# Filler matmuls on the tensor engine ahead of the edge-aggregation matmuls in the pipelined graph-attention loop

A Trainium2 kernel in raw Bass, reviewed for correctness before it was run.

## The reference

~~~python
import numpy as np
import jax
import jax.numpy as jnp
def _softmax(x, axis=-1):
    return jax.nn.softmax(x, axis=axis)
def _gelu(x):
    return jax.nn.gelu(x, approximate=True)
def _silu(x):
    return jax.nn.silu(x)
def _sigmoid(x):
    return jax.nn.sigmoid(x)
def _layernorm(x, axis=-1, eps=1e-05):
    m = jnp.mean(x, axis=axis, keepdims=True)
    v = jnp.var(x, axis=axis, keepdims=True)
    return (x - m) / jnp.sqrt(v + eps)
def _scatter_add(tgt, idx, src, axis=0):
    return tgt.at[idx].add(src)
def _segment_sum(src, seg, n):
    return jax.ops.segment_sum(src, seg, n)
kernel_name = 'mk_gnn_ffn_d1_gnn_r8_b2c252'
def setup_inputs(seed: int=0):
    np.random.seed(seed)
    _w = jnp.asarray
    def _rec_inputs():
        import jax
        import jax.numpy as jnp
        _gk = jax.random.key(seed)
        x = -0.0003713 + 1 * jax.random.normal(jax.random.fold_in(_gk, 1), (6250, 256), jnp.float32)
        src = jax.random.randint(jax.random.fold_in(_gk, 2), (200000,), 0, 6250, jnp.int32)
        dst = jnp.minimum((6250 * jax.random.uniform(jax.random.fold_in(_gk, 3), (200000,)) ** 2.0).astype(jnp.int32), 49999)
        _o = jnp.argsort(dst, stable=True)
        src = src[_o]
        dst = dst[_o]
        return (x, src, dst)
    x, src, dst = _rec_inputs()
    def _L0_gnn_setup():
        import jax, jax.numpy as jnp
        import numpy as np
        N_NODES = 6250
        N_EDGES = 100000
        IN_DIM = 256
        HEADS = 4
        HEAD_DIM = 64
        NEG_SLOPE = 0.2
        EPS = 1e-16
        key = jax.random.key(seed)
        k1, k2, k3, k4, k5 = jax.random.split(key, 5)
        x = jax.random.normal(k1, (N_NODES, IN_DIM), dtype=jnp.float32)
        edge_index = jax.random.randint(k2, (2, N_EDGES), 0, N_NODES, dtype=jnp.int64)
        W = jax.random.normal(k3, (IN_DIM, HEADS * HEAD_DIM), dtype=jnp.float32) * (1.0 / np.sqrt(IN_DIM))
        att_src = jax.random.normal(k4, (HEADS, HEAD_DIM), dtype=jnp.float32) * 0.1
        att_dst = jax.random.normal(k5, (HEADS, HEAD_DIM), dtype=jnp.float32) * 0.1
        bias = jnp.zeros((HEADS * HEAD_DIM,), dtype=jnp.float32)
        return {'x': x, 'edge_index': edge_index, 'W': W, 'att_src': att_src, 'att_dst': att_dst, 'bias': bias}
    _L0_gnn_all = _L0_gnn_setup()
    _L0_gnn_in = {k: v for k, v in _L0_gnn_all.items() if k in ('W', 'att_src', 'att_dst', 'bias')}
    del _L0_gnn_all
    def _L0_ffn_setup():
        import jax, jax.numpy as jnp
        import numpy as np
        E, D, H, TOP_K = (6, 256, 256, 2)
        ROUTER_H = D // 2
        key = jax.random.key(seed)
        ks = jax.random.split(key, 12)
        s = 1.0 / np.sqrt(D)
        sh = 1.0 / np.sqrt(H)
        sr = 1.0 / np.sqrt(ROUTER_H)
        return {'features': jax.random.normal(ks[0], (8, 512, D), dtype=jnp.float32), 'router_w1': jax.random.uniform(ks[1], (D, ROUTER_H), jnp.float32, -s, s), 'router_b1': jnp.zeros((ROUTER_H,), jnp.float32), 'router_w2': jax.random.uniform(ks[2], (ROUTER_H, E), jnp.float32, -sr, sr), 'router_b2': jnp.zeros((E,), jnp.float32), 'expert_w1': jax.random.uniform(ks[3], (E, D, H), jnp.float32, -s, s), 'expert_b1': jnp.zeros((E, H), jnp.float32), 'expert_w2': jax.random.uniform(ks[4], (E, H, H), jnp.float32, -sh, sh), 'expert_b2': jnp.zeros((E, H), jnp.float32), 'expert_w3': jax.random.uniform(ks[5], (E, H, D), jnp.float32, -sh, sh), 'expert_b3': jnp.zeros((E, D), jnp.float32)}
    _L0_ffn_all = _L0_ffn_setup()
    _L0_ffn_in = {k: v for k, v in _L0_ffn_all.items() if k in ('router_w1', 'router_b1', 'router_w2', 'router_b2', 'expert_w1', 'expert_b1', 'expert_w2', 'expert_b2', 'expert_w3', 'expert_b3')}
    del _L0_ffn_all
    return {'x': x, 'src': src, 'dst': dst, 'L0_gnn_W': _L0_gnn_in['W'], 'L0_gnn_att_src': _L0_gnn_in['att_src'], 'L0_gnn_att_dst': _L0_gnn_in['att_dst'], 'L0_gnn_bias': _L0_gnn_in['bias'], 'L0_ffn_router_w1': _L0_ffn_in['router_w1'], 'L0_ffn_router_b1': _L0_ffn_in['router_b1'], 'L0_ffn_router_w2': _L0_ffn_in['router_w2'], 'L0_ffn_router_b2': _L0_ffn_in['router_b2'], 'L0_ffn_expert_w1': _L0_ffn_in['expert_w1'], 'L0_ffn_expert_b1': _L0_ffn_in['expert_b1'], 'L0_ffn_expert_w2': _L0_ffn_in['expert_w2'], 'L0_ffn_expert_b2': _L0_ffn_in['expert_b2'], 'L0_ffn_expert_w3': _L0_ffn_in['expert_w3'], 'L0_ffn_expert_b3': _L0_ffn_in['expert_b3']}
def reference(x, src, dst, L0_gnn_W, L0_gnn_att_src, L0_gnn_att_dst, L0_gnn_bias, L0_ffn_router_w1, L0_ffn_router_b1, L0_ffn_router_w2, L0_ffn_router_b2, L0_ffn_expert_w1, L0_ffn_expert_b1, L0_ffn_expert_w2, L0_ffn_expert_b2, L0_ffn_expert_w3, L0_ffn_expert_b3):
    import jax
    import jax.numpy as jnp
    def _L0_gnn_ref(x, edge_index, W, att_src, att_dst, bias):
        import jax, jax.numpy as jnp
        import numpy as np
        N_NODES = 6250
        N_EDGES = 100000
        IN_DIM = 256
        HEADS = 4
        HEAD_DIM = 64
        NEG_SLOPE = 0.2
        EPS = 1e-16
        N = x.shape[0]
        loops = jnp.arange(N, dtype=edge_index.dtype)
        src = jnp.concatenate([edge_index[0], loops])
        dst = jnp.concatenate([edge_index[1], loops])
        h = (x @ W).reshape(N, HEADS, HEAD_DIM)
        alpha_s = jnp.einsum('nhc,hc->nh', h, att_src)
        alpha_d = jnp.einsum('nhc,hc->nh', h, att_dst)
        e = alpha_s[src] + alpha_d[dst]
        e = jax.nn.leaky_relu(e, negative_slope=NEG_SLOPE)
        m = jax.ops.segment_max(e, dst, num_segments=N)
        ex = jnp.exp(e - m[dst])
        s = jax.ops.segment_sum(ex, dst, num_segments=N)
        alpha = ex / (s[dst] + EPS)
        msg = h[src] * alpha[:, :, None]
        out = jax.ops.segment_sum(msg, dst, num_segments=N)
        return out.reshape(N, HEADS * HEAD_DIM) + bias
    def _L0_ffn_ref(features, router_w1, router_b1, router_w2, router_b2, expert_w1, expert_b1, expert_w2, expert_b2, expert_w3, expert_b3):
        import jax, jax.numpy as jnp
        import numpy as np
        E, D, H, TOP_K = (6, 256, 256, 2)
        ROUTER_H = D // 2
        rh = jax.nn.relu(features @ router_w1 + router_b1)
        expert_logits = jax.nn.softmax(rh @ router_w2 + router_b2, axis=-1)
        top_w, top_i = jax.lax.top_k(expert_logits, TOP_K)
        routing_weights = jax.nn.softmax(top_w, axis=-1)
        h1 = jax.nn.relu(jnp.einsum('bsd,edh->bseh', features, expert_w1) + expert_b1)
        h2 = jax.nn.relu(jnp.einsum('bseh,ehf->bsef', h1, expert_w2) + expert_b2)
        expert_out = jnp.einsum('bsef,efo->bseo', h2, expert_w3) + expert_b3
        sel = jnp.take_along_axis(expert_out, top_i[:, :, :, None], axis=2)
        combined = jnp.sum(sel * routing_weights[..., None], axis=2)
        return combined
    edge_index = jnp.stack([src, dst])
    x = x + _L0_gnn_ref(_layernorm(x, axis=-1), edge_index, L0_gnn_W, L0_gnn_att_src, L0_gnn_att_dst, L0_gnn_bias)
    x = x + _L0_ffn_ref(_layernorm(x, axis=-1)[None], L0_ffn_router_w1, L0_ffn_router_b1, L0_ffn_router_w2, L0_ffn_router_b2, L0_ffn_expert_w1, L0_ffn_expert_b1, L0_ffn_expert_w2, L0_ffn_expert_b2, L0_ffn_expert_w3, L0_ffn_expert_b3)[0]
    return x
_drawn_inputs = setup_inputs
def setup_inputs(seed=0):
    import zlib
    import numpy as np
    out = dict(_drawn_inputs(seed))
    spreads = {'L0_gnn_bias': (0.0, 0.1),
     'L0_ffn_router_b1': (0.0, 0.1),
     'L0_ffn_router_b2': (0.0, 0.1),
     'L0_ffn_expert_b1': (0.0, 0.706),
     'L0_ffn_expert_b2': (0.0, 0.299),
     'L0_ffn_expert_b3': (0.0, 0.1)}
    factors = {}
    for name, (base, spread) in spreads.items():
        noise = np.random.default_rng([zlib.crc32(name.encode()), seed]).standard_normal(out[name].shape)
        drawn = base * np.exp(spread * noise) if base else spread * noise
        out[name] = jnp.asarray(drawn.astype(out[name].dtype))
    for name, factor in factors.items():
        out[name] = (out[name] * factor).astype(out[name].dtype)
    return out
~~~

## The kernel before

This version passed the check below.

Parts that the change does not touch are left out, as marked.

~~~python
from contextlib import ExitStack
import concourse.bass as bass
from concourse import mybir
N_NODES, DIM, N_EDGES = 6250, 256, 200000
HEADS, HEAD_DIM = 4, 64
EXPERTS, ROUTER_H = 6, 128
SLOPE, LN_EPS, SUM_EPS = 0.2, 1e-5, 1e-16
P = 128
NW = -(-N_NODES // P)
LAST_ROWS = N_NODES - (NW - 1) * P
TILES = 4
GE = TILES * P
NG = -(-N_EDGES // GE)
UNROLL = 6
STEPS = -(-(NG + NW - 1) // UNROLL) * UNROLL
CHUNKS = 4
assert STEPS <= CHUNKS * P and NG <= CHUNKS * P
HC = HEAD_DIM + 1
ROW = HEADS * HC
BIG = 1.0e30
CAP = 1.0e18
PAD_DST = 1 << 20
BW = 7
NB = NW // BW
BN = BW * P
HALF = BN // 2
def block_parts(has_next):
    order = []
    for e in range(EXPERTS):
        if has_next and e >= 2:
            order.append((("sum", "norm", "turn", "route")[e - 2], None))
        if has_next or e + 1 < EXPERTS:
            order.append(("h1", e + 1))
        order.append(("h2", e))
        if e:
            order.append(("out", e - 1))
    return order + [("out", EXPERTS - 1)]
def gnn_moe_program(nc, x, src, dst, gat_w, att_src, att_dst, gat_bias, r_w1, r_b1, r_w2, r_b2,
                    e_w1, e_b1, e_w2, e_b2, e_w3, e_b3, out):
    f32, i32, bf16 = mybir.dt.float32, mybir.dt.int32, mybir.dt.bfloat16
    ALU, ACT, AX = mybir.AluOpType, mybir.ActivationFunctionType, mybir.AxisListType
    src_pad = nc.dram_tensor("src_pad", [NG + 1, GE], i32, kind="Internal").ap()
    dst_pad = nc.dram_tensor("dst_pad", [NG + 1, GE], i32, kind="Internal").ap()
    node_rows = nc.dram_tensor("node_rows", [NW * P, ROW], f32, kind="Internal").ap()
    flag_rows = nc.dram_tensor("flag_rows", [CHUNKS * P, TILES, HEADS, P], f32, kind="Internal").ap()
    window_list = nc.dram_tensor("window_list", [CHUNKS * P], i32, kind="Internal").ap()
    with ExitStack() as ctx:
        def sb(name, cols, dt=f32, parts=P):
            return ctx.enter_context(nc.sbuf_tensor(name, [parts, cols], dt))
        def sem(name):
            return ctx.enter_context(nc.semaphore(name))
        def sems(name, n):
            return [sem(f"{name}{i}") for i in range(n)]
        acc = sb("acc", NW * ROW)
        state = sb("state", NW * 8)
        parts3 = sb("parts3", NW * 24, bf16)
        ident = sb("ident", P)
        ident_b = sb("ident_b", P, bf16)
        iota_b = sb("iota_b", P, bf16)
        waug = sb("waug", 2 * (ROW + HEADS))
        ew1, ew2, ew3 = (sb(f"ew{i}", EXPERTS * 2 * 256) for i in (1, 2, 3))
        eb1, eb2 = (sb(f"eb{i}", EXPERTS * 2) for i in (1, 2))
        eb3 = sb("eb3", EXPERTS * DIM)
        rw1, rb1, rw2, rb2 = sb("rw1", 2 * ROUTER_H), sb("rb1", 1), sb("rw2", EXPERTS), sb("rb2", EXPERTS)
        gbias = sb("gbias", DIM)
        eps = sb("eps", 1)
        arena = sb("arena", UNROLL * (TILES * ROW + 2 * TILES * P))
        rows_at, oh_at = 0, UNROLL * TILES * ROW
        ohb_at = oh_at + UNROLL * TILES * P
        oht_at = ohb_at + UNROLL * TILES * P // 2
        column_data = sb("column_data", 3 * CHUNKS * P * TILES)
        columns = column_data[:, :].rearrange("p (s c) -> p s c", c=3 * TILES)
        flag_ring = sb("flag_ring", UNROLL * P, parts=16)
        scan_ring = sb("scan_ring", UNROLL * P, parts=16)
        idx_ring = sb("idx_ring", UNROLL * TILES, i32)
        col_ring = sb("col_ring", UNROLL * 2 * TILES)
        seg_ring = sb("seg_ring", UNROLL * 16, bf16)
        part_ring = sb("part_ring", UNROLL * 24, bf16)
        top = sb("top", HEADS)
        top_e = sb("top_e", HEADS)
        top_l = sb("top_l", HEADS)
        fall = sb("fall", UNROLL * HEADS)
        keep = sb("keep", UNROLL * HEADS)
        zsum = sb("zsum", 16)
        zlr = sb("zlr", 16)
        zexp = sb("zexp", UNROLL * 16)
        wexp = sb("wexp", UNROLL * 16)
        windows = sb("windows", CHUNKS * P, i32, parts=1)
        def rows(u):
            return arena[:, rows_at + u * TILES * ROW:rows_at + (u + 1) * TILES * ROW]
        def onehot32(u):
            return arena[:, oh_at + u * TILES * P:oh_at + (u + 1) * TILES * P]
        def onehot(u):
            return arena[:, ohb_at + u * TILES * P // 2:ohb_at + (u + 1) * TILES * P // 2].bitcast(bf16)
        def onehot_t(u):
            return arena[:, oht_at + u * TILES * P // 2:oht_at + (u + 1) * TILES * P // 2].bitcast(bf16)
        dst_i = arena[:, 0:2048].bitcast(i32)
        src_i = arena[:, 2048:4096].bitcast(i32)
        rel_q = arena[:, 4096:6144]
        change = arena[:, 6144:8192 + 4]
        end_q = arena[:, 8200:10248]
        src_f = arena[:, 10248:12296]
        before = column_data[:, 0:2048]
        iota_step = column_data[:, 2048:2560]
        tri = column_data[:, 2560:2688]
        ones = column_data[:, 2688:2816]
        small = sb("small", 96)
        step_no = small[:, 0:4]
        width = small[:, 4:12].rearrange("p (c two) -> p c two", two=2)
        shifted = small[:, 12:16]
        cum = small[:, 16:20]
        found = small[:, 20:28]
        win_f = small[:, 28:32]
        neg_w = small[:, 32:36]
        prev_f = small[:, 36:44]
        ints = sb("ints", 40, i32)
        prev_first, prev_last = ints[:, 0:4], ints[:, 4:8]
        prev_first_w, prev_last_w = ints[:, 8:12], ints[:, 12:16]
        group_no, win_i, first_w = ints[:, 16:20], ints[:, 20:24], ints[:, 24:28]
        pads = sb("pads", 2 * GE, i32, parts=1)
        xn0 = [arena[:, 4096 + i * BW * DIM:4096 + (i + 1) * BW * DIM] for i in (0, 1)]
        xnt0 = arena[:, 7680:8192]
        attb, att_prod = arena[:, 8192:8704], arena[:, 8704:8960]
        least = sb("least", 24)
        ad_rest = sb("ad_rest", 2 * NW * HEADS)
        ynt = [arena[:, i * 2 * BN:(i + 1) * 2 * BN] for i in (0, 1)]
        h1t = [arena[:, (2 + i) * 2 * BN:(3 + i) * 2 * BN] for i in (0, 1)]
        h2t = [arena[:, (4 + i) * 2 * BN:(5 + i) * 2 * BN] for i in (0, 1)]
        xblk = [column_data[:, i * BW * DIM:(i + 1) * BW * DIM] for i in (0, 1)]
        y = [sb(f"y{i}", BW * DIM) for i in (0, 1)]
        yn = column_data[:, 2 * BW * DIM:3 * BW * DIM]
        rht = arena[:, 12 * BN:13 * BN]
        stats3 = sb("stats3", BW * 6)
        mv3 = [sb(f"mv3_{i}", BW * 2) for i in (0, 1)]
        std = [sb(f"std{i}", BW) for i in (0, 1)]
        rstd = [sb(f"rstd{i}", BW) for i in (0, 1)]
        rsum28 = sb("rsum28", BW * HEADS)
        gate = [sb(f"gate{i}", BW * EXPERTS) for i in (0, 1)]
        rt = sb("rt", 12 * BW * EXPERTS)
        rev = sb("rev", BW * EXPERTS)
        bank = [ctx.enter_context(nc.psum_tensor(f"bank{i}", [P, 512], f32)) for i in range(8)]
        gat_in, bounds_ready = sem("gat_in"), sem("bounds_ready")
        weights_in, xblk_in = sem("weights_in"), sems("xblk_in", 2)
        consts = sem("consts")
        const_step = sem("const_step")
        dve_link, act_prep = sem("dve_link"), sem("act_prep")
        pads_set = sem("pads_set")
        edges_copied, bounds_in = sem("edges_copied"), sem("bounds_in")
        cum_ps, before_set, found_ps, groups_set = sem("cum_ps"), sem("before_set"), sem("found_ps"), sem("groups_set")
        group_rows_in = sem("group_rows_in")
        sched_set, flags_out, windows_out, windows_in = sem("sched_set"), sem("flags_out"), sem("windows_out"), sem("windows_in")
        col_ps, col_copied = sem("col_ps"), sem("col_copied")
        x_in = sems("x_in", 2)
        p1_stats, p1_var, p1_std, p1_rstd, p1_xn = (sem(f"p1_{n}") for n in ("stats", "var", "std", "rstd", "xn"))
        p1_xt_ps, p1_xt, p1_h, p1_acc, p1_ad = (sem(f"p1_{n}") for n in ("xt_ps", "xt", "h", "acc", "ad"))
        least_turn, least_ps, least_row, least_all = sem("least_turn"), sem("least_ps"), sem("least_row"), sem("least_all")
        shifted_set, self_fall, self_weight = sem("shifted_set"), sem("self_fall"), sem("self_weight")
        node_rows_out, waug_set, init_set = sem("node_rows_out"), sem("waug_set"), sem("init_set")
        idx_ready = sem("idx_ready")
        rows_in = sems("rows_in", UNROLL)
        flags_in = sems("flags_in", UNROLL)
        (cols_set, onehot_set, onehot32_set, oht_ps, oht_set, score_ps, scanned, scan_ps, seg_set, px_ps, parts_set,
         top_set, tope_set, lr_set, newmax_set, fall_set, keep_set, max_stored, ex_ps, zsum_set, zlr_set,
         z_set, wexp_set, w_set, msg_set, agg_ps, scaled, added) = (
            sem(n) for n in ("cols_set onehot_set onehot32_set oht_ps oht_set score_ps scanned scan_ps seg_set px_ps "
# ... lines 166 to 175 left out
        N_BOUNDS = 8
        N_WEIGHTS = 4 + 3 * EXPERTS + 3 + 1
# ... lines 178 to 265 left out
        def _(pool):
            pool.memset(pads[0:1, 0:GE], 0).then_inc(pads_set, 1)
            pool.memset(pads[0:1, GE:2 * GE], PAD_DST).then_inc(pads_set, 1)
            pool.memset(ident[:, :], 0.0).then_inc(const_step, 1)
            pool.memset(ident_b[:, :], 0.0).then_inc(const_step, 1)
            pool.memset(tri, 1.0).then_inc(const_step, 1)
            pool.wait_ge(const_step, 3)
            for m in (ident, ident_b):
                pool.affine_select(out=m[:, :], in_=m[:, :], compare_op=ALU.not_equal, fill=1.0,
                                   base=0, pattern=[[-1, P]], channel_multiplier=1).then_inc(consts, 1)
            pool.affine_select(out=tri, in_=tri, compare_op=ALU.is_ge, fill=0.0,
                               base=0, pattern=[[1, P]], channel_multiplier=-1).then_inc(consts, 1)
            pool.iota(iota_b[:, :], [[1, P]], base=0, channel_multiplier=0,
                      allow_small_or_imprecise_dtypes=True).then_inc(consts, 1)
            pool.iota(iota_step, [[1, CHUNKS * P]], base=1, channel_multiplier=0,
                      allow_small_or_imprecise_dtypes=True).then_inc(consts, 1)
            pool.iota(step_no, [[P, CHUNKS]], base=1, channel_multiplier=1,
                      allow_small_or_imprecise_dtypes=True).then_inc(consts, 1)
            pool.iota(rev[:, :], [[0, BW], [-1, EXPERTS]], base=EXPERTS, channel_multiplier=0,
                      allow_small_or_imprecise_dtypes=True).then_inc(consts, 1)
            pool.memset(ones, 1.0).then_inc(consts, 1)
            pool.memset(eps[:, :], LN_EPS).then_inc(consts, 1)
# ... lines 288 to 301 left out
            with pool.Fori(1, STEPS // UNROLL) as it:
                for u in range(UNROLL):
                    pool.wait_ge(idx_ready, it * UNROLL + (u + 1))
                    pool.wait_ge(agg_ps, it * UNROLL + (u - UNROLL + 1))
                    pool.nop(nofuse=True)
                    gather(u)
        FIRST_IT, LAST_IT = 2, STEPS // UNROLL - 1
        def iterate(eng, body):
            for k in range(-1, FIRST_IT * UNROLL):
                body(k // UNROLL, k % UNROLL, lambda off: 0 <= k + off < STEPS)
            with eng.Fori(FIRST_IT, LAST_IT) as it:
                for u in range(UNROLL):
                    body(it, u, lambda off: True)
            for k in range(LAST_IT * UNROLL, STEPS + 2):
                body(k // UNROLL, k % UNROLL, lambda off: 0 <= k + off < STEPS)
        def iterate_blocks(eng, run):
            with eng.Fori(0, NB // 2) as it:
                for par in range(2):
                    run(it * 2 + par, par, True)
            run(NB - 1, (NB - 1) % 2, False)
        @block.scalar
        def _(act):
# ... lines 324 to 359 left out
            def act_iter(it, u, on):
# ... lines 361 to 365 left out
                if on(-2):
                    u2 = (u - 2) % UNROLL
                    w = seen[u2] if u >= 3 else window_of(it + (u - 2) // UNROLL, u2)
                    act.wait_ge(keep_set, k - 1)
                    if on(-3):
                        act.wait_ge(added, k - 2)
                    act.nop(nofuse=True)
                    for h in range(HEADS):
                        part = acc[:, bass.ds(w * ROW + h * HC, HC)]
                        last = act.activation(part, part, ACT.Copy, scale=keep[:, u2 * HEADS + h:u2 * HEADS + h + 1])
                    last.then_inc(scaled, 1)
                if on(3):
                    it3, u3 = it + (u + 3) // UNROLL, (u + 3) % UNROLL
                    if not isinstance(it3, int) or it3 > 0:
                        act.wait_ge(rows_in[u3], it3 * (16 * TILES))
                        act.nop(nofuse=True)
                    stage_columns(it3, u3)
                if on(-1):
                    act.wait_ge(z_set, k)
                    act.activation(wexp[:, v * 16:v * 16 + 16], zexp[:, v * 16:v * 16 + 16], ACT.Exp).then_inc(wexp_set, 1)
                if on(1):
                    n = (u + 1) % UNROLL
                    act.wait_ge(onehot_set, k + 2)
                    act.activation(onehot32(n), onehot(n), ACT.Copy).then_inc(onehot32_set, 1)
                    act.wait_ge(oht_ps, k + 2)
                    act.activation(onehot_t(n), bank[n % 2][:, :].bitcast(bf16)[:, 0:TILES * P], ACT.Copy).then_inc(oht_set, 1)
                    w = seen[n] = window_of(it + (u + 1) // UNROLL, n)
                    act.activation(part_ring[:, n * 24:(n + 1) * 24], parts3[:, bass.ds(w * 24, 24)], ACT.Copy).then_inc(parts_set, 1)
            iterate(act, act_iter)
            act.wait_ge(weights_in, 16 * N_WEIGHTS)
            act.wait_ge(added, STEPS)
            def front_act(b, par, piece):
                if piece == "norm":
                    act.wait_ge(p3_var, (b + 1) * BW)
                    act.activation(std[par][:, :].unsqueeze(2), mv3[par][:, :].rearrange("p (t two) -> p t two", two=2)[:, :, 1:2],
                                   ACT.Sqrt, bias=eps[:, 0:1]).then_inc(p3_std, 1)
                elif piece == "turn":
                    for g in range(4):
                        nt = 2 if g < 3 else 1
                        act.wait_ge(p3_yt_ps, b * 4 + (g + 1))
                        act.activation(ynt[par][:, :].rearrange("p (k n) -> p k n", k=2)[:, :, 2 * g * P:(2 * g + nt) * P]
                                       .rearrange("p k (t n) -> p t k n", t=nt),
                                       bank[6 + g % 2][:, 0:nt * DIM].rearrange("p (t k n) -> p t k n", t=nt, k=2),
                                       ACT.Copy).then_inc(p3_yt, 1)
                    for half in range(2):
                        act.wait_ge(p3_rh_ps, b * 2 + (half + 1))
                        act.activation(rht[:, half * HALF:(half + 1) * HALF], bank[6 + half][:, 0:HALF], ACT.Relu,
                                       bias=rb1[:, 0:1]).then_inc(p3_rh, 1)
                elif piece == "route":
                    act.wait_ge(p3_ex_in, b + 1)
                    act.activation(rt[:, 42:84], rt[:, 0:42], ACT.Exp).then_inc(p3_ex_out, 1)
                    act.wait_ge(p3_e2_in, b + 1)
                    act.activation(rt[:, 7 * 42 + 7:7 * 42 + 14], rt[:, 7 * 42:7 * 42 + 7], ACT.Exp).then_inc(p3_e2_out, 1)
            def hidden_act(s, par, e, layer):
                to, bias, ready, done = ((h1t[par], eb1, h1_ps, h1_set), (h2t[par], eb2, h2_ps, h2_set))[layer]
                for m in range(2):
                    for half in range(2):
                        i = 2 * m + half
                        act.wait_ge(ready, s * 4 + (i + 1))
                        act.activation(to[:, m * BN + half * HALF:m * BN + (half + 1) * HALF], bank[i][:, 0:HALF],
                                       ACT.Relu, bias=bias[:, 2 * e + m:2 * e + m + 1]).then_inc(done, 1)
            for piece in ("norm", "turn", "route"):
                front_act(0, 0, piece)
            act.activation(eps[:, 0:1], eps[:, 0:1], ACT.Copy).then_inc(h2_set, 4)
            hidden_act(0, 0, 0, 0)
            def act_block(b, par, has_next):
                for kind, e in block_parts(has_next):
                    if kind in ("sum", "norm", "turn", "route"):
                        front_act(b + 1, 1 - par, kind)
                    elif kind == "h1":
                        hidden_act(b * EXPERTS + e, e % 2, e % EXPERTS, 0)
                    elif kind == "h2":
                        hidden_act(b * EXPERTS + e, e % 2, e, 1)
            iterate_blocks(act, act_block)
        @block.tensor
        def _(pe):
            pe.wait_ge(consts, 9)
            def p1_turn(t):
                pe.wait_ge(p1_xn, t + 1)
                if t >= 2:
                    pe.wait_ge(p1_xt, t - 1)
                b, i = t // BW, t % BW
                for kk in range(2):
                    last = pe.transpose(bank[t % 2][:, kk * P:(kk + 1) * P], xn0[b % 2][:, i * DIM + kk * P:i * DIM + (kk + 1) * P], ident[:, :])
                last.then_inc(p1_xt_ps, 1)
            def p1_project(t):
                s = t % 2
                pe.wait_ge(p1_xt, t + 1)
                if t >= 2:
                    pe.wait_ge(p1_ad, t - 1)
                for kk in range(2):
                    last = pe.matmul(bank[2 + s][:, 0:ROW + HEADS], xnt0[:, s * DIM + kk * P:s * DIM + (kk + 1) * P],
                                     waug[:, kk * (ROW + HEADS):(kk + 1) * (ROW + HEADS)], start=(kk == 0), stop=(kk == 1))
                last.then_inc(p1_h, 1)
            p1_turn(0)
            pe.wait_ge(waug_set, 1)
            for t in range(NW):
                if t + 1 < NW:
                    p1_turn(t + 1)
                p1_project(t)
                if t == 0:
                    pe.wait_ge(before_set, 1)
                    pe.matmul(bank[6][:, 0:CHUNKS], tri, width[:, :, 1:2].rearrange("p c o -> p (c o)"), start=True, stop=False)
                    pe.matmul(bank[6][:, 0:CHUNKS], ones, shifted, start=False, stop=True).then_inc(cum_ps, 1)
                    pe.wait_ge(before_set, 2)
                    for q in range(CHUNKS):
                        for c in range(CHUNKS):
                            last = pe.matmul(bank[7][:, 2 * q:2 * q + 2], before[:, c * 512 + q * P:c * 512 + (q + 1) * P],
                                             width[:, c, :], start=(c == 0), stop=(c == CHUNKS - 1))
                    last.then_inc(found_ps, 1)
            pe.wait_ge(least_turn, 1)
            pe.transpose(bank[6][0:HEADS, 0:P], least[:, 0:HEADS], ident[:, :]).then_inc(least_ps, 1)
            pe.wait_ge(least_row, 1)
            pe.matmul(bank[7][:, 0:HEADS], ones[0:HEADS, :], least[0:HEADS, 8:12], start=True, stop=True).then_inc(least_all, 1)
            pe.wait_ge(sched_set, 1)
            n = 0
            for q in range(CHUNKS):
                for of in (rel_q, end_q, src_f):
                    if n >= 2:
                        pe.wait_ge(col_copied, n - 1)
                    for j in range(TILES):
                        last = pe.transpose(bank[4 + n % 2][:, j * P:(j + 1) * P], of[:, q * GE + j * P:q * GE + (j + 1) * P], ident[:, :])
                    last.then_inc(col_ps, 1)
                    n += 1
            def pe_iter(it, u, on):
                k = it * UNROLL + u
                v = (u - 1) % UNROLL
                def sum_rows(tiles):
                    for j in tiles:
                        last = pe.matmul(bank[6 + v % 2][:, 0:ROW], onehot32(v)[:, j * P:(j + 1) * P],
                                         rows(v)[:, j * ROW:(j + 1) * ROW], start=(j == 0), stop=(j == TILES - 1))
                    return last
                if on(0):
                    pe.wait_ge(scanned, k + 1)
                    pe.nop(nofuse=True)
                    pe.transpose(bank[3][:, 0:16], scan_ring[:, u * P:(u + 1) * P], ident[0:16, 0:16]).then_inc(scan_ps, 1)
                if on(1):
                    n = (u + 1) % UNROLL
                    pe.wait_ge(onehot_set, k + 2)
                    if on(-1):
                        pe.wait_ge(oht_set, k)
                    for j in range(TILES):
                        last = pe.transpose(bank[n % 2][:, :].bitcast(bf16)[:, j * P:(j + 1) * P], onehot(n)[:, j * P:(j + 1) * P], ident_b[:, :])
                    last.then_inc(oht_ps, 1)
                if on(0):
                    pe.wait_ge(seg_set, k + 1)
                    for j in range(TILES):
                        last = pe.matmul(bank[4][:, j * 4:j * 4 + 4], onehot(u)[:, j * P:(j + 1) * P],
                                         seg_ring[:, u * 16 + j * 4:u * 16 + j * 4 + 4], start=True, stop=True)
                    last.then_inc(px_ps, 1)
                if on(-1):
                    pe.wait_ge(onehot32_set, k)
                    pe.wait_ge(msg_set, k)
                    sum_rows(range(0, TILES // 2))
                if on(0):
                    pe.wait_ge(oht_set, k + 1)
                    pe.wait_ge(newmax_set, k + 1)
                    for j in range(TILES):
                        for part in range(3):
                            last = pe.matmul(bank[5][:, j * 8:j * 8 + 8], onehot_t(u)[:, j * P:(j + 1) * P],
                                             part_ring[:, u * 24 + part * 8:u * 24 + part * 8 + 8],
                                             start=(part == 0), stop=(part == 2))
                    last.then_inc(ex_ps, 1)
                if on(1):
                    n = (u + 1) % UNROLL
                    pe.wait_ge(rows_in[n], (it + (u + 1) // UNROLL + 1) * (16 * TILES))
                    scores = rows(n).rearrange("p (r c) -> p r c", c=HC)[:, :, HEAD_DIM:HC].rearrange("p r o -> p (r o)")
                    pe.transpose(bank[2][0:16, 0:P], scores, ident[:, :]).then_inc(score_ps, 1)
                if on(-1):
                    sum_rows(range(TILES // 2, TILES)).then_inc(agg_ps, 1)
            iterate(pe, pe_iter)
            pe.wait_ge(weights_in, 16 * N_WEIGHTS)
            def front_pe(b, par, piece):
                if piece != "turn":
                    return
                pe.wait_ge(p3_yn, b + 1)
                for g in range(4):
                    nt = 2 if g < 3 else 1
                    if g >= 2:
                        pe.wait_ge(p3_yt, b * 4 + (g - 1))
                    for i in range(nt):
                        t = 2 * g + i
                        for kk in range(2):
                            last = pe.transpose(bank[6 + g % 2][:, (2 * i + kk) * P:(2 * i + kk + 1) * P],
                                                yn[:, t * DIM + kk * P:t * DIM + (kk + 1) * P], ident[:, :])
                    last.then_inc(p3_yt_ps, 1)
                pe.wait_ge(p3_yt, b * 4 + 4)
                for half in range(2):
                    for kk in range(2):
                        last = pe.matmul(bank[6 + half][:, 0:HALF], rw1[:, kk * ROUTER_H:(kk + 1) * ROUTER_H],
                                         ynt[par][:, kk * BN + half * HALF:kk * BN + (half + 1) * HALF],
                                         start=(kk == 0), stop=(kk == 1))
                    last.then_inc(p3_rh_ps, 1)
                pe.wait_ge(p3_rh, b * 2 + 2)
                for t in range(BW):
                    last = pe.matmul(bank[6][:, t * EXPERTS:(t + 1) * EXPERTS], rht[:, t * P:(t + 1) * P], rw2[:, :],
                                     start=True, stop=True)
                last.then_inc(p3_lg_ps, 1)
            def hidden_pe(s, par, e, ypar, layer, before):
                frm = ynt[ypar] if layer == 0 else h1t[par]
                w, done = ((ew1, h1_ps), (ew2, h2_ps))[layer]
                if layer == 1:
                    pe.wait_ge(h1_set, s * 4 + 4)
                for m in range(2):
                    for half in range(2):
                        i = 2 * m + half
                        if before == "h2 of s-2":
                            pe.wait_ge(h2_set, s * 4 + (i - 3))
                        elif before == "h1 of s+1":
                            pe.wait_ge(h1_set, s * 4 + (i + 5))
                        elif before == "h2 of s-1":
                            pe.wait_ge(h2_set, s * 4 + (i + 1))
                        for kk in range(2):
                            last = pe.matmul(bank[i][:, 0:HALF], w[:, e * 512 + kk * 256 + m * P:e * 512 + kk * 256 + (m + 1) * P],
                                             frm[:, kk * BN + half * HALF:kk * BN + (half + 1) * HALF],
                                             start=(kk == 0), stop=(kk == 1))
                        last.then_inc(done, 1)
            def out_pe(s, par, e):
                pe.wait_ge(h2_set, s * 4 + 8)
                for t in range(BW):
                    pe.wait_ge(o_used, s * BW + (t + 1))
                    for kk in range(2):
                        last = pe.matmul(bank[4 + (e + t) % 2][:, 0:DIM], h2t[par][:, kk * BN + t * P:kk * BN + (t + 1) * P],
                                         ew3[:, e * 512 + kk * 256:e * 512 + (kk + 1) * 256], start=(kk == 0), stop=(kk == 1))
                    last.then_inc(o_ps, 1)
            front_pe(0, 0, "turn")
            hidden_pe(0, 0, 0, 0, 0, None)
            pe.wait_ge(h1_set, 4)
            def pe_block(b, par, has_next):
                for kind, e in block_parts(has_next):
                    if kind in ("sum", "norm", "turn", "route"):
                        front_pe(b + 1, 1 - par, kind)
                    elif kind == "h1":
                        hidden_pe(b * EXPERTS + e, e % 2, e % EXPERTS, par if e < EXPERTS else 1 - par, 0, "h2 of s-2")
                    elif kind == "h2":
                        hidden_pe(b * EXPERTS + e, e % 2, e, par, 1,
                                  "h1 of s+1" if has_next or e + 1 < EXPERTS else "h2 of s-1")
                    else:
                        out_pe(b * EXPERTS + e, e % 2, e)
            iterate_blocks(pe, pe_block)
        @block.vector
        def _(dve):
            links = [0]
            def link(ins):
                links[0] += 1
                ins.then_inc(dve_link, 1)
                dve.wait_ge(dve_link, links[0])
            def p1_norm(b):
                xb, mv, n0 = y[b % 2], mv3[b % 2], b * BW
                dve.wait_ge(x_in[b % 2], 32 * (b // 2 + 1))
                if b >= 2:
                    dve.wait_ge(p1_h, n0 - BW)
                for i in range(BW):
                    dve.bn_stats(stats3[:, i * 6:(i + 1) * 6], xb[:, i * DIM:(i + 1) * DIM]).then_inc(p1_stats, 1)
                for i in range(BW):
                    dve.wait_ge(p1_stats, n0 + i + 1)
                    dve.bn_aggr(mv[:, 2 * i:2 * i + 2], stats3[:, i * 6:(i + 1) * 6]).then_inc(p1_var, 1)
            def p1_apply(b):
                xb, mv, n0 = y[b % 2], mv3[b % 2], b * BW
                dve.wait_ge(p1_std, b + 1)
                dve.reciprocal(rstd[b % 2][:, :], std[b % 2][:, :]).then_inc(p1_rstd, 1)
                dve.wait_ge(p1_rstd, b + 1)
                for i in range(BW):
                    dve.tensor_scalar(xn0[b % 2][:, i * DIM:(i + 1) * DIM], xb[:, i * DIM:(i + 1) * DIM],
                                      mv[:, 2 * i:2 * i + 1], rstd[b % 2][:, i:i + 1], ALU.subtract, ALU.mult).then_inc(p1_xn, 1)
            def p1_take(t):
                s = t % 2
                dve.wait_ge(p1_h, t + 1)
                dve.tensor_copy(acc[:, t * ROW:(t + 1) * ROW], bank[2 + s][:, 0:ROW]).then_inc(p1_acc, 1)
                dve.tensor_copy(state[:, t * 8 + 4:t * 8 + 8], bank[2 + s][:, ROW:ROW + HEADS]).then_inc(p1_ad, 1)
            link(dve.memset(ints[:, 3:4], 0))
            link(dve.memset(ints[:, 7:8], P * 1000))
            dve.memset(small[:, 60:61], 0.0).then_inc(bounds_ready, 1)
            p1_norm(0)
            dve.wait_ge(gat_in, 16 * 5)
            for kk in range(2):
                o = kk * (ROW + HEADS)
                feats = waug[:, o:o + ROW].rearrange("p (h c) -> p h c", c=HC)
                for which in range(2):
                    link(dve.tensor_tensor(att_prod.rearrange("p (h c) -> p h c", h=HEADS), feats[:, :, 0:HEAD_DIM],
                                           attb[:, which * DIM:(which + 1) * DIM].rearrange("p (h c) -> p h c", h=HEADS), ALU.mult))
                    to = feats[:, :, HEAD_DIM:HC] if which == 0 else waug[:, o + ROW:o + ROW + HEADS].unsqueeze(2)
                    link(dve.tensor_reduce(to, att_prod.rearrange("p (h c) -> p h c", h=HEADS), AX.X, ALU.add))
            dve.memset(small[:, 59:60], 0.0).then_inc(waug_set, 1)
            p1_apply(0)
            dve.wait_ge(consts, 9)
            dve.wait_ge(bounds_in, 16 * N_BOUNDS)
            link(dve.tensor_single_scalar(ints[:, 8:16], ints[:, 0:8], 7, ALU.arith_shift_right))
            link(dve.tensor_copy(prev_f, ints[:, 8:16]))
            link(dve.memset(width, 1.0))
            link(dve.scalar_tensor_tensor(width[:, :, 1:2].rearrange("p c o -> p (c o)"), prev_f[:, 4:8], 1.0, prev_f[:, 0:4], ALU.add, ALU.subtract))
            link(dve.memset(shifted, 0.0))
            for c in range(1, CHUNKS):
                link(dve.tensor_tensor(shifted[:, c:c + 1], shifted[:, c - 1:c], width[:, c - 1, 1:2], ALU.add))
            dve.memset(small[:, 61:62], 0.0).then_inc(before_set, 1)
            dve.wait_ge(cum_ps, 1)
            link(dve.tensor_copy(cum, bank[6][:, 0:CHUNKS]))
            for c in range(CHUNKS):
                link(dve.tensor_scalar(before[:, c * 512:(c + 1) * 512], iota_step, cum[:, c:c + 1], None, ALU.is_ge))
            dve.memset(small[:, 61:62], 0.0).then_inc(before_set, 1)
            dve.wait_ge(found_ps, 1)
            link(dve.tensor_copy(found, bank[7][:, 0:2 * CHUNKS]))
# ... lines 668 to 737 left out
            def dve_iter(it, u, on):
# ... lines 739 to 742 left out
                def one_hot(tiles):
                    n = (u + 1) % UNROLL
                    for j in tiles:
                        last = dve.tensor_scalar(onehot(n)[:, j * P:(j + 1) * P], iota_b[:, :], col_ring[:, n * 8 + j:n * 8 + j + 1],
                                                 None, ALU.is_equal)
                    return last
# ... lines 749 to 804 left out
                if on(0):
                    dve.wait_ge(newmax_set, k + 1)
                    dve.tensor_tensor(fall[:, u * HEADS:(u + 1) * HEADS], state[:, bass.ds(w * 8, 4)], new, ALU.subtract).then_inc(fall_set, 1)
                    dve.wait_ge(fall_set, k + 1)
                    dve.nop(nofuse=True)
                    dve.tensor_copy(state[:, bass.ds(w * 8, 4)], new).then_inc(max_stored, 1)
            iterate(dve, dve_iter)
# ... lines 812 to 821 left out
            T = [rt[:, i * 42:(i + 1) * 42] for i in range(12)]
            C = [T[i].rearrange("p (t e) -> p t e", e=EXPERTS) for i in range(12)]
            REV = rev[:, :].rearrange("p (t e) -> p t e", e=EXPERTS)
# ... lines 825 to 828 left out
            def front_dve(b, par, piece):
# ... lines 830 to 841 left out
                elif piece == "norm":
                    for t in range(BW):
                        dve.bn_stats(stats3[:, t * 6:(t + 1) * 6], yb[:, t * DIM:(t + 1) * DIM]).then_inc(p3_stats, 1)
                    for t in range(BW):
                        dve.wait_ge(p3_stats, b * BW + (t + 1))
                        dve.nop(nofuse=True)
                        dve.bn_aggr(mv[:, 2 * t:2 * t + 2], stats3[:, t * 6:(t + 1) * 6]).then_inc(p3_var, 1)
                    dve.wait_ge(p3_std, b + 1)
# ... lines 850 to 909 left out
_INS = ["x", "src", "dst", "L0_gnn_W", "L0_gnn_att_src", "L0_gnn_att_dst", "L0_gnn_bias", "L0_ffn_router_w1",
        "L0_ffn_router_b1", "L0_ffn_router_w2", "L0_ffn_router_b2", "L0_ffn_expert_w1", "L0_ffn_expert_b1",
        "L0_ffn_expert_w2", "L0_ffn_expert_b2", "L0_ffn_expert_w3", "L0_ffn_expert_b3"]
def kernel(**inputs):
# ... lines 914 to 919 left out
    for name in _INS:
        a = _np.ascontiguousarray(inputs[name])
        arrays[f"in_{name}"] = a
        args.append(nc.dram_tensor(f"in_{name}", a.shape, _mybir.dt.from_np(a.dtype), kind="ExternalInput").ap())
    args.append(nc.dram_tensor("out_dram", (N_NODES, DIM), _mybir.dt.float32, kind="ExternalOutput").ap())
# ... lines 925 to 928 left out
~~~

## The change

The tensor engine idles in each edge step while it waits for the weighted messages, and an idle array falls back to a slower clock. The change issues `FILL = 2` extra bf16 matmuls of an identity against the current one-hot tile in that gap. They land in the PSUM bank that the step's aggregation is about to overwrite with `start=True`, so the results are discarded and the later fp32 matmuls should run on a warm array.

~~~diff
--- before.py
+++ after.py
@@ -11,8 +11,9 @@
 TILES = 4
 GE = TILES * P
 NG = -(-N_EDGES // GE)
 UNROLL = 6
+FILL = 2
 STEPS = -(-(NG + NW - 1) // UNROLL) * UNROLL
 CHUNKS = 4
 assert STEPS <= CHUNKS * P and NG <= CHUNKS * P
 HC = HEAD_DIM + 1
@@ -513,8 +514,10 @@
                         last = pe.matmul(bank[4][:, j * 4:j * 4 + 4], onehot(u)[:, j * P:(j + 1) * P],
                                          seg_ring[:, u * 16 + j * 4:u * 16 + j * 4 + 4], start=True, stop=True)
                     last.then_inc(px_ps, 1)
                 if on(-1):
+                    for _ in range(FILL):
+                        pe.matmul(bank[6 + v % 2][:, 0:512], ident_b[:, :], onehot(u)[:, 0:512], start=True, stop=True)
                     pe.wait_ge(onehot32_set, k)
                     pe.wait_ge(msg_set, k)
                     sum_rows(range(0, TILES // 2))
                 if on(0):
~~~

## The check

The check is the build for the chip, then a run in the instruction-level simulator with its race detector on. The run must end, and the outputs must be finite and agree with the reference within bounds. The ways it can end:

A. it passes
B. a data race: two accesses to the same memory (SBUF, PSUM or DRAM) that nothing orders, a PSUM bank conflict among them
C. a semaphore race: a wait that different increments can meet, or an increment or clear that is not ordered with a wait and can change what the wait sees
D. deadlock or hang: instructions wait on each other for ever, whether the build finds the cycle, the simulator stops, or the run times out
E. NaN or inf turns up in an output or on the way
F. wrong values: finite, but they differ from the reference by more than the check allows
G. a read of memory that was never written or still holds another tile's data, or an access out of bounds
H. the build refuses the kernel: no space, an operand or instruction that the hardware rules do not allow, or a check of the builder such as low-precision accumulation
I. the chip stops the program with an error

## The review, before the run

**What is new.** In `pe_iter` under `on(-1)`, two matmuls write `bank[6 + v % 2][:, 0:512]`. They are issued before `pe.wait_ge(onehot32_set, k)` and `pe.wait_ge(msg_set, k)`. Those two waits used to guard the first write to that bank for step k-1.

**Operands.** `ident_b` is finished by `pe.wait_ge(consts, 9)`; the nine increments are two identities, `tri`, four iotas, `ones` and `eps`. `onehot(u)` belongs to step k, and trip k-1 already waited `onehot_set >= k+1`. At k = STEPS no step k exists, so slot 0 still holds step 438: written, finite and not being rewritten. Both operands are bf16, with K = M = 128 and N = 512, exactly one fp32 bank.

**Operand reuse.** The vector engine rewrites a one-hot slot six steps later, behind tensor-engine results issued after the fill. In the expert phase the arena is reused only behind `added >= STEPS`, which follows the last fill.

**Values.** `sum_rows` begins with `start=True` at j = 0 on the same in-order engine, so the filler result is overwritten in columns 0:260. Columns 260:512 are not part of the aggregate. No group is open in that bank when the fill's `start=True` clears it, because step k-3's group has closed. The half-finished group of step k-1 begins after the fill. No later fill is issued until that group is complete.

**Semaphores.** The fills carry no increment and no wait, so counts are unchanged and no cycle is added.

**Bank reuse, the real question.** The bank last held step k-3. The vector engine reads it when it adds into `acc`. Scalar scales step k-2 in trip k, and the loops run to k = STEPS+1, so that add is the `on(-2)` part of the vector trip. Step k-3 is therefore added in vector trip k-1.

- Ordinary trips: before the fill the tensor engine waits `onehot_set >= k+2`. Vector trip k produces that one-hot, since `one_hot` writes slot `(u + 1) % UNROLL`. All of vector trip k-1 has then completed, including the add. Safe.
- First trips: k = 1 and 2 reuse banks 6 and 7 from the prelude. The earlier `least_row`, `sched_set` and one-hot waits put the prelude's reads behind them. Safe.
- k = STEPS-1 = 443: `on(1)` is false, but `scanned >= 444` and `seg_set >= 444` remain. The segment values for step 443 come from vector trip 443, after the add of step 440. Safe on that reading.
- k = STEPS = 444 (NG = 391, NW = 49, 439 rounded up to 444): `on(0)` and `on(1)` are both false. The fill is the first thing the trip does, with no wait in front. It writes bank 7 for step 443; the previous tenant is step 441, added in vector trip 443. The latest vector signals seen are `msg_set >= 443` and `newmax_set >= 444`, both from trip 443. They cover the add only if it is issued before one of them.

The add's exact place is in omitted lines. The visible end of `dve_iter` reopens `if on(0):` with `dve.wait_ge(newmax_set, k + 1)`, so work under another condition probably sits between the new maximum and this tail. One-hot work cannot be there, because the tensor engine needs it before the products that feed the maximum. Message work is unlikely, because the tensor engine waits for messages before it waits for the maximum. The add is the natural candidate. In that case nothing orders the vector read of bank 7 with the last fill. The old code was safe because `msg_set >= 444` comes from vector trip 444. By the Trainium skill's page "PSUM — Partial Sum Buffer", a tensor write and a vector read of the same bank and quadrant must be kept apart by a semaphore.

If the add instead precedes the maximum or the messages, `newmax_set >= 444` closes the hole and the change is harmless. The place that deserves least trust is the drain trip k = STEPS.

Chances: A 42%, B 50%, C 1%, D 1%, E 1%, F 2%, G 1%, H 1%, I 1%.

Forecast: B

## The result

The version failed with a data race.

~~~text
PsumBankConflict: PSUM bank conflict (core 0): PE WRITE(bank7) and the earlier DVE READ(bank7) both use PSUM bank 7, partitions 0-31, and nothing orders them: the earlier instruction is DVE instruction #8301 and engine PE is only synchronized with DVE instructions through #8300. Two engines may not access one 2048-byte PSUM bank within the same 32-partition quadrant at the same time, reads included and whether or not their bytes overlap (here partitions 0-127 on DVE and 0-127 on PE): the bank is one single-ported RAM per partition and the hardware does not arbitrate. On trn2 the NEFF runs to completion and NRT reports TRAINIUM_NC_ERROR_TYPE_PSUM_COLLISION (NRT_EXEC_COMPLETED_WITH_ERR, code 1004), a colliding read can return corrupted data and a colliding Activation or DVE write is mostly dropped; measured for every pairing of a PE write, an Activation read or write and a DVE read or write in one block, clean across quadrants and across banks. Order the two with a semaphore wait, or put them on different banks. (neuron-cc's scheduler fences such pairs, in a pass concourse does not run; Tile serializes the accesses to each PSUM bank.)
Prior Instruction I-7846 : DVE TensorTensor out=[dt.float32@acc_set:R[DVE_tmp_7851][[12740, 128], [1, 260]]] in=[dt.float32@acc_set:R[DVE_tmp_7851][[12740, 128], [1, 260]], dt.float32@bank7_set:[[512, 128], [1, 260]]] op=AluOpType.add  update:S[added]++1
Current Instruction I-4291 :  PE Matmult out=[dt.float32@bank7_set:[[512, 128], [1, 512]]] in=[dt.bfloat16@arena_set+18624:[[24768, 128], [1, 512]], dt.bfloat16@ident_b_set:[[128, 128], [1, 128]]] start_tensor_calc=True stop_tensor_calc=True tile_size=(128, 128) tile_position=(0, 0) 
~~~

## The repair

A later version passed the same check. Against the failing version:

~~~diff
--- before.py
+++ after.py
@@ -509,18 +509,20 @@
                         last = pe.transpose(bank[n % 2][:, :].bitcast(bf16)[:, j * P:(j + 1) * P], onehot(n)[:, j * P:(j + 1) * P], ident_b[:, :])
                     last.then_inc(oht_ps, 1)
                 if on(0):
                     pe.wait_ge(seg_set, k + 1)
                     for j in range(TILES):
                         last = pe.matmul(bank[4][:, j * 4:j * 4 + 4], onehot(u)[:, j * P:(j + 1) * P],
                                          seg_ring[:, u * 16 + j * 4:u * 16 + j * 4 + 4], start=True, stop=True)
                     last.then_inc(px_ps, 1)
                 if on(-1):
+                    if on(-3):
+                        pe.wait_ge(added, k - 2)
                     for _ in range(FILL):
                         pe.matmul(bank[6 + v % 2][:, 0:512], ident_b[:, :], onehot(u)[:, 0:512], start=True, stop=True)
                     pe.wait_ge(onehot32_set, k)
                     pe.wait_ge(msg_set, k)
                     sum_rows(range(0, TILES // 2))
                 if on(0):
                     pe.wait_ge(oht_set, k + 1)
                     pe.wait_ge(newmax_set, k + 1)
                     for j in range(TILES):
~~~

## Why

**The place.** The two fill matmuls write `bank[6 + v % 2][:, 0:512]` ahead of `pe.wait_ge(msg_set, k)`, the wait that used to stand before the first write to that bank in every trip.

**Which trip.** The refused matmul reads `arena_set+18624`. `ohb_at` is 6·1040 + 6·512 = 9312 fp32 columns, or 18624 in bf16 elements, so the operand is `onehot(0)` and u = 0. Then v = 5 and the bank is 6 + 5 % 2 = 7, as reported.

NG = 391 and NW = 49 give 439 steps, rounded up to STEPS = 444. With u = 0 the candidates are k = 6, 12, …, 438 and 444. For each up to 438, `on(1)` holds and the tensor engine has already waited `onehot_set >= k+2`. Vector trip k makes that one-hot, after all of vector trip k-1. That leaves k = 444. The message prints no trip number.

**Order of events.**
- At k = 443 (v = 4) the tensor engine waits `msg_set >= 443` and `newmax_set >= 444`. `on(1)` is false. It then finishes step 442's sums in bank 6.
- At k = 444, `on(0)` and `on(1)` are both false. The `on(-1)` body runs for step 443, and the fill is its first instruction, with no wait in front.
- Bank 7 last held step 441, slot 3. The vector engine reads it in the add that the tool prints, the one with `update:S[added]++1`. By the `on(-2)` stage and the loop end STEPS + 2, that add belongs to vector trip 443.
- The tool says the tensor engine is synchronized with the vector engine only through #8300, and the add is #8301. The add is therefore the very next vector instruction after the last one known to be done.

Before the change the first write to bank 7 in this trip came after `msg_set >= 444`. Step 443's messages follow the add in vector order, so that wait covered the bank without naming it.

**The repair.** `if on(-3):` with `pe.wait_ge(added, k - 2)` now stands before the fills. At k = 444 it asks for 442 adds, steps 0 to 441, and the increment sits on the reading instruction itself. In general it asks for step k-3, the previous tenant of the same bank, since banks alternate by step. The guard skips k = 1 and 2, where no edge step has used that bank yet. No other line differs.

This cures the fault rather than hiding it: the fill cannot start until the read has completed. In trips up to 442 the order already followed from the one-hot wait. The version with the wait passed, so it causes no deadlock.

**Not settled.** The add's source line is among those left out. Whether #8300 is the new-maximum instruction is not shown; it fits, because `newmax_set >= 444` is the tensor engine's last wait on the vector engine before the fill. Whether a single fill, or skipping the fill at k = 444, would also pass was not run.

## On a chip

Yes, if the two accesses overlap in time. The Trainium skill's page "PSUM — Partial Sum Buffer" says a tensor-engine write and a vector read in one bank and quadrant are not arbitrated: the run ends with status 1004 and the read can return wrong data. By the code, a late enough add would also read the fill's values in columns 0:260 and add them into `acc`; neither was run on a chip.

## The review in hindsight

The forecast was right. The step that decided it was evaluating the `on(...)` guards at k = STEPS = 444: with `on(0)` and `on(1)` both false, "The fill is the first thing the trip does, with no wait in front". The review then named the bank (7), the previous tenant (step 441), the vector trip (443) and the old guard (`msg_set >= 444`). The message agrees: bank 7, an operand in one-hot slot 0, and a vector add as the earlier reader.

The 42% left on A rested on one question, whether the add is issued before or after the last vector signal the tensor engine had seen. Those lines are left out above, and the review argued for the outcome that occurred by ruling out one-hot work in the space after the new maximum and calling message work there unlikely. The gap in the run, #8300 against #8301, is exactly that question.

## What to carry to other kernels

When an instruction is moved or added ahead of existing waits, list what those waits covered besides their named purpose. Here a wait for messages was also what kept a PSUM bank from being rewritten while another engine read it. In a software pipeline, evaluate every stage guard in the first and last trips, because waits that protect the steady state can vanish in the drain while the new write remains. A discarded write still occupies its bank, so check that it is ordered after every earlier access to that bank by another engine, as the repair does here with the semaphore that the reader itself increments.
